# Two-layer binarized 3x3 convolution block in raw Bass: half-image packing into fp16, five engine streams over 32 images, four-slot buffering

A Trainium2 kernel in raw Bass, reviewed for correctness before it was run.

## The reference

~~~python
import numpy as np
import jax
import jax.numpy as jnp
def _softmax(x, axis=-1):
    return jax.nn.softmax(x, axis=axis)
def _gelu(x):
    return jax.nn.gelu(x, approximate=True)
def _silu(x):
    return jax.nn.silu(x)
def _sigmoid(x):
    return jax.nn.sigmoid(x)
def _layernorm(x, axis=-1, eps=1e-5):
    m = jnp.mean(x, axis=axis, keepdims=True)
    v = jnp.var(x, axis=axis, keepdims=True)
    return (x - m) / jnp.sqrt(v + eps)
def _scatter_add(tgt, idx, src, axis=0):
    return tgt.at[idx].add(src)
def _segment_sum(src, seg, n):
    return jax.ops.segment_sum(src, seg, n)
kernel_name = 'mk_conv_seq_d1_conv_nchw256_86b073'
def setup_inputs(seed: int = 0):
    np.random.seed(seed)
    _w = jnp.asarray
    def _rec_inputs():
        import jax
        import jax.numpy as jnp
        _gk = jax.random.key(seed)
        x = -0.0002091 + 1 * jax.random.normal(jax.random.fold_in(_gk, 1), (32, 256, 56, 56), jnp.float32)
        return x
    x = _rec_inputs()
    def _L0_conv_setup():
        import jax, jax.numpy as jnp
        import numpy as np
        EPS = 1e-05
        @jax.custom_vjp
        def binarize(x):
            return jnp.where(x >= 0, 1.0, -1.0).astype(x.dtype)
        def _bin_fwd(x):
            return (binarize(x), x)
        def _bin_bwd(x, g):
            return (g * (jnp.abs(x) <= 1.0).astype(g.dtype),)
        binarize.defvjp(_bin_fwd, _bin_bwd)
        def bconv3x3(x, w, stride=1):
            bx = binarize(x)
            bw = binarize(w)
            return jax.lax.conv_general_dilated(bx, bw, window_strides=(stride, stride), padding=[(1, 1), (1, 1)], dimension_numbers=('NCHW', 'OIHW', 'NCHW'))
        def bn(x, gamma, beta, mean, var):
            inv = gamma / jnp.sqrt(var + EPS)
            return x * inv[None, :, None, None] + (beta - mean * inv)[None, :, None, None]
        def channel_shuffle(x, groups=2):
            b, c, h, w = x.shape
            x = x.reshape(b, groups, c // groups, h, w)
            x = jnp.transpose(x, (0, 2, 1, 3, 4))
            return x.reshape(b, c, h, w)
        def hardtanh(x):
            return jnp.clip(x, -1.0, 1.0)
        key = jax.random.key(seed)
        ks = jax.random.split(key, 13)
        P = 128
        inp = {'x': jax.random.normal(ks[0], (32, 2 * P, 56, 56), jnp.float32), 'w1': jax.random.normal(ks[1], (P, P, 3, 3), jnp.float32) * 0.05, 'w2': jax.random.normal(ks[2], (P, P, 3, 3), jnp.float32) * 0.05, 'bn1_gamma': jax.random.uniform(ks[3], (P,), jnp.float32, 0.5, 1.5), 'bn1_beta': jax.random.normal(ks[4], (P,), jnp.float32) * 0.1, 'bn1_mean': jax.random.normal(ks[5], (P,), jnp.float32), 'bn1_var': jax.random.uniform(ks[6], (P,), jnp.float32, 0.5, 1.5), 'bn2_gamma': jax.random.uniform(ks[7], (P,), jnp.float32, 0.5, 1.5), 'bn2_beta': jax.random.normal(ks[8], (P,), jnp.float32) * 0.1, 'bn2_mean': jax.random.normal(ks[9], (P,), jnp.float32), 'bn2_var': jax.random.uniform(ks[10], (P,), jnp.float32, 0.5, 1.5), 'move0_bias': jax.random.normal(ks[11], (P,), jnp.float32) * 0.01, 'move1_bias': jax.random.normal(ks[12], (P,), jnp.float32) * 0.01}
        return inp
    _L0_conv_all = _L0_conv_setup()
    _L0_conv_in = {k: v for k, v in _L0_conv_all.items() if k in ('w1', 'w2', 'bn1_gamma', 'bn1_beta', 'bn1_mean', 'bn1_var', 'bn2_gamma', 'bn2_beta', 'bn2_mean', 'bn2_var', 'move0_bias', 'move1_bias', )}
    del _L0_conv_all
    return {
        "x": x,
        "L0_conv_w1": _L0_conv_in["w1"],
        "L0_conv_w2": _L0_conv_in["w2"],
        "L0_conv_bn1_gamma": _L0_conv_in["bn1_gamma"],
        "L0_conv_bn1_beta": _L0_conv_in["bn1_beta"],
        "L0_conv_bn1_mean": _L0_conv_in["bn1_mean"],
        "L0_conv_bn1_var": _L0_conv_in["bn1_var"],
        "L0_conv_bn2_gamma": _L0_conv_in["bn2_gamma"],
        "L0_conv_bn2_beta": _L0_conv_in["bn2_beta"],
        "L0_conv_bn2_mean": _L0_conv_in["bn2_mean"],
        "L0_conv_bn2_var": _L0_conv_in["bn2_var"],
        "L0_conv_move0_bias": _L0_conv_in["move0_bias"],
        "L0_conv_move1_bias": _L0_conv_in["move1_bias"],
    }
def reference(x, L0_conv_w1, L0_conv_w2, L0_conv_bn1_gamma, L0_conv_bn1_beta, L0_conv_bn1_mean, L0_conv_bn1_var, L0_conv_bn2_gamma, L0_conv_bn2_beta, L0_conv_bn2_mean, L0_conv_bn2_var, L0_conv_move0_bias, L0_conv_move1_bias):
    import jax
    import jax.numpy as jnp
    def _L0_conv_ref(x, w1, w2, bn1_gamma, bn1_beta, bn1_mean, bn1_var, bn2_gamma, bn2_beta, bn2_mean, bn2_var, move0_bias, move1_bias):
        import jax, jax.numpy as jnp
        import numpy as np
        EPS = 1e-05
        @jax.custom_vjp
        def binarize(x):
            return jnp.where(x >= 0, 1.0, -1.0).astype(x.dtype)
        def _bin_fwd(x):
            return (binarize(x), x)
        def _bin_bwd(x, g):
            return (g * (jnp.abs(x) <= 1.0).astype(g.dtype),)
        binarize.defvjp(_bin_fwd, _bin_bwd)
        def bconv3x3(x, w, stride=1):
            bx = binarize(x)
            bw = binarize(w)
            return jax.lax.conv_general_dilated(bx, bw, window_strides=(stride, stride), padding=[(1, 1), (1, 1)], dimension_numbers=('NCHW', 'OIHW', 'NCHW'))
        def bn(x, gamma, beta, mean, var):
            inv = gamma / jnp.sqrt(var + EPS)
            return x * inv[None, :, None, None] + (beta - mean * inv)[None, :, None, None]
        def channel_shuffle(x, groups=2):
            b, c, h, w = x.shape
            x = x.reshape(b, groups, c // groups, h, w)
            x = jnp.transpose(x, (0, 2, 1, 3, 4))
            return x.reshape(b, c, h, w)
        def hardtanh(x):
            return jnp.clip(x, -1.0, 1.0)
        P = w1.shape[0]
        x_act, x_idle = (x[:, :P], x[:, P:])
        residual = x_act
        out = bn(bconv3x3(x_act, w1, stride=1), bn1_gamma, bn1_beta, bn1_mean, bn1_var)
        out = hardtanh(out + residual)
        x_idle = x_idle + move0_bias[None, :, None, None]
        out = channel_shuffle(jnp.concatenate([out, x_idle], axis=1))
        x_act2, x_idle2 = (out[:, :P], out[:, P:])
        residual = x_act2
        out = bn(bconv3x3(x_act2, w2, stride=1), bn2_gamma, bn2_beta, bn2_mean, bn2_var)
        out = hardtanh(out + residual)
        x_idle2 = x_idle2 + move1_bias[None, :, None, None]
        out = channel_shuffle(jnp.concatenate([out, x_idle2], axis=1))
        return out
    def _gn(v, G=32, eps=1e-5):
        B_, C_, H_, W_ = v.shape
        g = v.reshape(B_, G, C_ // G, H_, W_)
        m = jnp.mean(g, axis=(2, 3, 4), keepdims=True)
        s = jnp.var(g, axis=(2, 3, 4), keepdims=True)
        return ((g - m) / jnp.sqrt(s + eps)).reshape(v.shape)
    def _ln_c(v, eps=1e-6):
        m = jnp.mean(v, axis=1, keepdims=True)
        s = jnp.var(v, axis=1, keepdims=True)
        return (v - m) / jnp.sqrt(s + eps)
    def _ln_t(v, eps=1e-5):
        m = jnp.mean(v, axis=-1, keepdims=True)
        s = jnp.var(v, axis=-1, keepdims=True)
        return (v - m) / jnp.sqrt(s + eps)
    def _to_tokens(v):
        B_, C_, H_, W_ = v.shape
        return v.reshape(B_, C_, H_ * W_).transpose(0, 2, 1)
    def _from_tokens(t, like):
        B_, C_, H_, W_ = like.shape
        return t.transpose(0, 2, 1).reshape(B_, C_, H_, W_)
    x = _L0_conv_ref(x, L0_conv_w1, L0_conv_w2, L0_conv_bn1_gamma, L0_conv_bn1_beta, L0_conv_bn1_mean, L0_conv_bn1_var, L0_conv_bn2_gamma, L0_conv_bn2_beta, L0_conv_bn2_mean, L0_conv_bn2_var, L0_conv_move0_bias, L0_conv_move1_bias)
    return x
_drawn_inputs = setup_inputs
def setup_inputs(seed=0):
    import zlib
    import numpy as np
    out = dict(_drawn_inputs(seed))
    spreads = {}
    factors = {'L0_conv_bn2_beta': 4.816, 'L0_conv_bn2_var': 2.829, 'L0_conv_move1_bias': 8.0}
    for name, (base, spread) in spreads.items():
        noise = np.random.default_rng([zlib.crc32(name.encode()), seed]).standard_normal(out[name].shape)
        drawn = base * np.exp(spread * noise) if base else spread * noise
        out[name] = jnp.asarray(drawn.astype(out[name].dtype))
    for name, factor in factors.items():
        out[name] = (out[name] * factor).astype(out[name].dtype)
    return out
~~~

## The kernel

A first version; none has passed the check yet.

The kernel computes both binary convolutions, batch norms, clips and channel shuffles for 32 images in one pass. The upper and lower halves of each sign image are packed into one fp16 value as (2047·low + up)/2, so each convolution streams half the pixels. ScalarE recovers the low half by rounding, and a matmul with −2047 times the identity removes it from PSUM. The five engines run a software pipeline over images: layer 1 of image n overlaps layer 2 of image n−1 and the finish of image n−2, with hand-written semaphores and four buffer slots.

~~~python
import concourse.bass as bass
from concourse import mybir
from contextlib import ExitStack
IMAGES = 32
P = 128
HALF = P // 2
SIDE = 56
PIX = SIDE * SIDE
TAPS = 9
EPS = 1e-5
RADIX = 2047.0
ROUNDER = 1.5 * 2.0 ** 23
HROWS = SIDE // 2
VROWS = HROWS + 2
PITCH = SIDE + 2
CHUNK_ROWS = 7
CHUNKS = HROWS // CHUNK_ROWS
CHUNK = CHUNK_ROWS * SIDE
BANK = 512
HPIX = HROWS * SIDE
SLOTS = 4
GAMMA, BETA, MEAN, VAR, MOVE0, MOVE1 = 0, 2, 4, 6, 8, 9
def steps(fori):
    yield 0, 0
    yield 0, 1
    with fori(0, IMAGES // SLOTS - 1) as it:
        for c in range(2, 2 + SLOTS):
            yield it, c
    for c in range(2, 2 + SLOTS):
        yield IMAGES // SLOTS - 1, c
def image(it, c):
    if isinstance(it, int) and not 0 <= SLOTS * it + c < IMAGES:
        return None
    return it * SLOTS + c, c % SLOTS, it + c // SLOTS
def binary_block(nc, x, w1, w2, params, out):
    fp32, fp16 = mybir.dt.float32, mybir.dt.float16
    ALU, ACT = mybir.AluOpType, mybir.ActivationFunctionType
    ctx = ExitStack()
    with ctx:
        def sb(name, shape, dt):
            return ctx.enter_context(nc.sbuf_tensor(name, shape, dt))
        def sem(name):
            return ctx.enter_context(nc.semaphore(name))
        act = [sb(f"act{s}", [P, PIX], fp32) for s in range(SLOTS)]
        mix = [sb(f"mix{s}", [P, PIX], fp32) for s in range(SLOTS)]
        idle = [sb(f"idle{s}", [P, PIX], fp32) for s in range(SLOTS)]
        upper = [sb(f"upper{k}", [P, VROWS * SIDE], fp16) for k in (1, 2)]
        lower = [sb(f"lower{k}", [P, VROWS * SIDE], fp16) for k in (1, 2)]
        packed = [sb(f"packed{k}", [P, 2 + VROWS * PITCH + 2], fp16) for k in (1, 2)]
        rounded = [sb(f"rounded{k}", [P, HPIX], fp32) for k in (1, 2)]
        low_conv = [sb(f"low_conv{k}", [P, HPIX], fp16) for k in (1, 2)]
        signs = [sb(f"signs{k}", [P, TAPS * P], fp16) for k in (1, 2)]
        unpack = sb("unpack", [P, P], fp16)
        par = sb("par", [P, 10], fp32)
        t = sb("t", [P, 32], fp32)
        conv = [ctx.enter_context(nc.psum_tensor(f"conv{k}", [P, CHUNKS * BANK], fp32)) for k in (1, 2)]
        raw_w = [act[SLOTS - 1][:, k * TAPS * P:(k + 1) * TAPS * P] for k in (0, 1)]
        sv, ss, sr, sq, inv = (t[:, 2 * k:2 * k + 2] for k in range(5))
        bias, gain, low, high = (t[:, 2 * k:2 * k + 2] for k in range(5, 9))
        shift = t[:, 18:19]
        thresh = t[:, 19:20]
        idle_add = t[:, 20:21]
        mean_inv = t[:, 22:24]
        clip_bias = t[:, 24:26]
        s_par = sem("s_par")
        s_w = sem("s_w")
        s_var = sem("s_var")
        s_sqrt = sem("s_sqrt")
        s_chain = sem("s_chain")
        s_params = sem("s_params")
        s_unpack0 = sem("s_unpack0")
        s_unpack = sem("s_unpack")
        s_signs = sem("s_signs")
        act_in = [sem(f"act_in{s}") for s in range(SLOTS)]
        mix_in = [sem(f"mix_in{s}") for s in range(SLOTS)]
        idle_in = [sem(f"idle_in{s}") for s in range(SLOTS)]
        mix_out = [sem(f"mix_out{s}") for s in range(SLOTS)]
        idle_out = [sem(f"idle_out{s}") for s in range(SLOTS)]
        halves_ready = [sem(f"halves_ready{k}") for k in (1, 2)]
        packed_ready = [sem(f"packed_ready{k}") for k in (1, 2)]
        conv_ready = [sem(f"conv_ready{k}") for k in (1, 2)]
        rounded_ready = [sem(f"rounded_ready{k}") for k in (1, 2)]
        low_ready = [sem(f"low_ready{k}") for k in (1, 2)]
        up_ready = [sem(f"up_ready{k}") for k in (1, 2)]
        low_summed = [sem(f"low_summed{k}") for k in (1, 2)]
        up_summed = [sem(f"up_summed{k}") for k in (1, 2)]
        mix_clipped = sem("mix_clipped")
        idle_clipped = sem("idle_clipped")
        out_clipped = sem("out_clipped")
        idle_final = sem("idle_final")
        out_final = sem("out_final")
        s_begin = sem("s_begin")
        def rows(tile, first, count, pitch=SIDE):
            return tile[:, first * pitch:(first + count) * pitch]
        def bank_view(k):
            return conv[k][:, :].rearrange("p (c n) -> p c n", n=BANK)[:, :, 0:CHUNK]
        def chunk_view(ap):
            return ap.rearrange("p (c n) -> p c n", n=CHUNK)
        block = ctx.enter_context(nc.Block())
        @block.sync
        def _(sp):
            sp.dma_start(par[:, :], params).then_inc(s_par, 16)
            def channels(n, first, count):
                return x[bass.ds(n, 1), first:first + count, :].rearrange("a p n -> (a p) n")
            def load_act(n, slot, turn, reused=True):
                if reused:
                    sp.wait_ge(mix_clipped, n - (SLOTS - 1))
                    sp.wait_ge(idle_clipped, n - (SLOTS - 1))
                sp.dma_start(act[slot][:, :], channels(n, 0, P)).then_inc(act_in[slot], 16)
            def load_idle(n, slot, turn, reused=True):
                if reused:
                    sp.wait_ge(idle_out[slot], turn * 32)
                sp.dma_start(idle[slot][0:HALF, :], channels(n, P + HALF, HALF)).then_inc(idle_in[slot], 16)
            def load_mix(n, slot, turn, reused=True):
                if reused:
                    sp.wait_ge(mix_out[slot], turn * 32)
                sp.dma_start(mix[slot][HALF:P, :], channels(n, P, HALF)).then_inc(mix_in[slot], 16)
            def store(tile, ready, done, n, slot, turn, lanes):
                sp.wait_ge(ready, n + 1)
                for first, channel in lanes:
                    dst = out[bass.ds(n, 1), :, channel, :].rearrange("a j n -> (a j) n")
                    sp.dma_start(dst, tile[slot][first:first + HALF, :]).then_inc(done[slot], 16)
            load_act(*image(0, 0), reused=False)
            for k, w in enumerate((w1, w2)):
                sp.dma_start(raw_w[k], w).then_inc(s_w, 16)
            load_act(*image(0, 1), reused=False)
            load_mix(*image(0, 0), reused=False)
            load_idle(*image(0, 0), reused=False)
            load_idle(*image(0, 1), reused=False)
            for it, c in steps(sp.Fori):
                act_next, mix_next, idle_now, mix_now = (image(it, c + d) for d in (2, 1, -1, -2))
                reused = not (isinstance(it, int) and it == 0)
                if act_next:
                    if not reused and c == 1:
                        sp.wait_ge(s_signs, 1)
                    load_act(*act_next, reused)
                if idle_now:
                    store(idle, idle_final, idle_out, *idle_now, ((0, 3), (HALF, 1)))
                if act_next:
                    load_idle(*act_next, reused)
                if mix_now:
                    store(mix, out_final, mix_out, *mix_now, ((HALF, 2), (0, 0)))
                if mix_next:
                    load_mix(*mix_next, reused)
            for s in range(SLOTS):
                sp.wait_ge(idle_out[s], 32 * (IMAGES // SLOTS))
                sp.wait_ge(mix_out[s], 32 * (IMAGES // SLOTS))
        @block.vector
        def _(dve):
            links = [0]
            def link(ins):
                links[0] += 1
                ins.then_inc(s_chain, 1)
                dve.wait_ge(s_chain, links[0])
            def pack(k, src, thr, n, reused=True):
                if reused:
                    dve.wait_ge(packed_ready[k], n)
                nc.vector.tensor_scalar(rows(upper[k], 1, HROWS + 1), rows(src, 0, HROWS + 1), thr, (RADIX + 1) / 2,
                                        ALU.is_ge, ALU.subtract)
                nc.vector.tensor_scalar(rows(lower[k], 0, HROWS + 1), rows(src, HROWS - 1, HROWS + 1), thr, RADIX,
                                        ALU.is_ge, ALU.mult).then_inc(halves_ready[k], 1)
                dve.wait_ge(halves_ready[k], n + 1)
                if reused:
                    dve.wait_ge(conv_ready[k], n)
                inner = packed[k][:, 2:2 + VROWS * PITCH].rearrange("p (r c) -> p r c", c=PITCH)[:, :, 0:SIDE]
                nc.vector.tensor_tensor(inner, upper[k][:, :].rearrange("p (r c) -> p r c", c=SIDE),
                                        lower[k][:, :].rearrange("p (r c) -> p r c", c=SIDE),
                                        ALU.add).then_inc(packed_ready[k], 1)
            def sum_low(k, tile, n):
                dve.wait_ge(low_ready[k], n + 1)
                nc.vector.scalar_tensor_tensor(out=rows(tile, HROWS, HROWS), in0=low_conv[k][:, :],
                                               scalar=gain[:, k:k + 1], in1=rows(tile, HROWS, HROWS),
                                               op0=ALU.mult, op1=ALU.add).then_inc(low_summed[k], 1)
            def sum_up(k, tile, n):
                dve.wait_ge(up_ready[k], n + 1)
                x_up = chunk_view(rows(tile, 0, HROWS))
                nc.vector.scalar_tensor_tensor(out=x_up, in0=bank_view(k), scalar=gain[:, k:k + 1], in1=x_up,
                                               op0=ALU.mult, op1=ALU.add).then_inc(up_summed[k], 1)
            for k in (0, 1):
                nc.vector.memset(rows(upper[k], 0, 1), -RADIX / 2)
                nc.vector.memset(rows(lower[k], VROWS - 1, 1), RADIX / 2)
                ins = nc.vector.memset(packed[k][:, :], 0.0)
            link(ins)
            dve.wait_ge(s_par, 16)
            nc.vector.tensor_scalar(sv, par[:, VAR:VAR + 2], EPS, None, ALU.add).then_inc(s_var, 1)
            dve.wait_ge(act_in[0], 16)
            pack(0, act[0], 0.0, 0, reused=False)
            dve.wait_ge(s_w, 32)
            for k in (0, 1):
                link(nc.vector.tensor_scalar(signs[k][:, :], raw_w[k], 0.0, 2.0, ALU.is_ge, ALU.mult))
                ins = nc.vector.tensor_scalar(signs[k][:, :], signs[k][:, :], 1.0, None, ALU.subtract)
            ins.then_inc(s_signs, 1)
            dve.wait_ge(s_sqrt, 1)
            link(nc.vector.reciprocal(sr, ss))
            link(nc.vector.tensor_tensor(sq, sv, sr, ALU.mult))
            link(nc.vector.tensor_tensor(sr, ss, sq, ALU.add))
            link(nc.vector.tensor_scalar(sq, sr, 0.5, None, ALU.mult))
            link(nc.vector.reciprocal(sr, sq))
            link(nc.vector.tensor_tensor(inv, par[:, GAMMA:GAMMA + 2], sr, ALU.mult))
            link(nc.vector.tensor_tensor(mean_inv, par[:, MEAN:MEAN + 2], inv, ALU.mult))
            link(nc.vector.tensor_tensor(bias, par[:, BETA:BETA + 2], mean_inv, ALU.subtract))
            link(nc.vector.tensor_scalar(gain, inv, 2.0, None, ALU.mult))
            link(nc.vector.tensor_copy(shift[0:HALF, :], bias[0:HALF, 0:1]))
            link(nc.vector.tensor_copy(shift[HALF:P, :], par[HALF:P, MOVE0:MOVE0 + 1]))
            link(nc.vector.tensor_scalar(thresh, shift, -1.0, None, ALU.mult))
            link(nc.vector.tensor_copy(clip_bias[:, 0:1], bias[:, 0:1]))
            link(nc.vector.tensor_tensor(clip_bias[:, 1:2], bias[:, 1:2], shift, ALU.add))
            link(nc.vector.tensor_scalar(low, clip_bias, -1.0, -1.0, ALU.mult, ALU.add))
            link(nc.vector.tensor_scalar(high, clip_bias, -1.0, 1.0, ALU.mult, ALU.add))
            link(nc.vector.tensor_tensor(idle_add[0:HALF, :], par[0:HALF, MOVE0:MOVE0 + 1],
                                         par[0:HALF, MOVE1:MOVE1 + 1], ALU.add))
            nc.vector.tensor_tensor(idle_add[HALF:P, :], bias[HALF:P, 0:1], par[HALF:P, MOVE1:MOVE1 + 1],
                                    ALU.add).then_inc(s_params, 1)
            dve.wait_ge(s_params, 1)
            for it, c in steps(dve.Fori):
                now, before, last, ahead = (image(it, c + d) for d in (0, -1, -2, 1))
                if last:
                    sum_low(1, mix[last[1]], last[0])
                if before:
                    n, slot, turn = before
                    dve.wait_ge(mix_in[slot], turn * 16 + 16)
                    dve.wait_ge(mix_clipped, n + 1)
                    pack(1, mix[slot], thresh, n, reused=last is not None)
                if last:
                    sum_up(1, mix[last[1]], last[0])
                if ahead:
                    n, slot, turn = ahead
                    dve.wait_ge(act_in[slot], turn * 16 + 16)
                    pack(0, act[slot], 0.0, n)
                if now:
                    sum_low(0, act[now[1]], now[0])
                    sum_up(0, act[now[1]], now[0])
        @block.tensor
        def _(pe):
            def taps(k, first, count):
                for tap in range(first, first + count):
                    kh, kw = divmod(tap, 3)
                    for chunk in range(CHUNKS):
                        at = 2 + (chunk * CHUNK_ROWS + kh) * PITCH + kw - 1
                        window = packed[k][:, at:at + CHUNK_ROWS * PITCH].rearrange("p (r c) -> p r c", c=PITCH)
                        ins = nc.tensor.matmul(conv[k][:, chunk * BANK:chunk * BANK + CHUNK],
                                               signs[k][:, tap * P:(tap + 1) * P], window[:, :, 0:SIDE],
                                               start=(tap == 0), stop=(tap == TAPS - 1))
                return ins
            def take_off(k, n):
                pe.wait_ge(low_ready[k], n + 1)
                for chunk in range(CHUNKS):
                    ins = nc.tensor.matmul(conv[k][:, chunk * BANK:chunk * BANK + CHUNK], unpack[:, :],
                                           low_conv[k][:, chunk * CHUNK:(chunk + 1) * CHUNK],
                                           start=False, stop=True, skip_group_check=True)
                ins.then_inc(up_ready[k], 1)
            pe.wait_ge(s_signs, 1)
            pe.wait_ge(s_unpack, 1)
            for it, c in steps(pe.Fori):
                now, before, last = (image(it, c - d) for d in range(3))
                if now:
                    n = now[0]
                    pe.wait_ge(packed_ready[0], n + 1)
                    if before:
                        pe.wait_ge(up_summed[0], n)
                    taps(0, 0, 5)
                if last:
                    take_off(1, last[0])
                if now:
                    taps(0, 5, TAPS - 5).then_inc(conv_ready[0], 1)
                if before:
                    n = before[0]
                    pe.wait_ge(packed_ready[1], n + 1)
                    if last:
                        pe.wait_ge(up_summed[1], n)
                    taps(1, 0, 6)
                if now:
                    take_off(0, now[0])
                if before:
                    taps(1, 6, TAPS - 6).then_inc(conv_ready[1], 1)
        @block.scalar
        def _(act_engine):
            act_engine.wait_ge(s_var, 1)
            nc.scalar.activation(ss, sv, ACT.Sqrt).then_inc(s_sqrt, 1)
            act_engine.wait_ge(s_params, 1)
            def round_low(k, n):
                act_engine.wait_ge(conv_ready[k], n + 1)
                nc.scalar.activation(chunk_view(rounded[k][:, :]), bank_view(k), ACT.Copy, bias=ROUNDER,
                                     scale=1.0 / RADIX).then_inc(rounded_ready[k], 1)
            def narrow_low(k, n, reused):
                act_engine.wait_ge(rounded_ready[k], n + 1)
                if reused:
                    act_engine.wait_ge(low_summed[k], n)
                    act_engine.wait_ge(up_ready[k], n)
                nc.scalar.activation(low_conv[k][:, :], rounded[k][:, :], ACT.Copy, bias=-ROUNDER,
                                     scale=1.0).then_inc(low_ready[k], 1)
            for it, c in steps(act_engine.Fori):
                now, before, last = (image(it, c - d) for d in range(3))
                if now:
                    round_low(0, now[0])
                    narrow_low(0, now[0], before)
                if before:
                    n, slot, turn = before
                    act_engine.wait_ge(idle_in[slot], turn * 16 + 16)
                    act_engine.wait_ge(idle_clipped, n + 1)
                    nc.scalar.activation(idle[slot][:, :], idle[slot][:, :], ACT.Identity,
                                         bias=idle_add).then_inc(idle_final, 1)
                if last:
                    n, slot, turn = last
                    act_engine.wait_ge(out_clipped, n + 1)
                    nc.scalar.activation(mix[slot][:, :], mix[slot][:, :], ACT.Identity,
                                         bias=clip_bias[:, 1:2]).then_inc(out_final, 1)
                if before:
                    round_low(1, before[0])
                    narrow_low(1, before[0], last)
        @block.gpsimd
        def _(pool):
            nc.gpsimd.memset(unpack[:, :], 0.0).then_inc(s_unpack0, 1)
            pool.wait_ge(s_unpack0, 1)
            nc.gpsimd.affine_select(out=unpack[:, :], in_=unpack[:, :], compare_op=ALU.not_equal, fill=-RADIX,
                                    base=0, pattern=[[-1, P]], channel_multiplier=1).then_inc(s_unpack, 1)
            pool.wait_ge(s_params, 1)
            def begin():
                pool.sem_inc(s_begin, 1)
            for it, c in steps(pool.Fori):
                now, before, last = (image(it, c - d) for d in range(3))
                if last:
                    n, slot, turn = last
                    pool.wait_ge(idle_clipped, n + 2 if before else n + 1)
                    pool.wait_ge(low_summed[1], n + 1)
                    pool.wait_ge(up_summed[1], n + 1)
                    begin()
                    nc.gpsimd.tensor_scalar(mix[slot][:, :], mix[slot][:, :], high[:, 1:2], low[:, 1:2],
                                            ALU.min, ALU.max).then_inc(out_clipped, 1)
                if now:
                    n, slot, turn = now
                    pool.wait_ge(low_summed[0], n + 1)
                    pool.wait_ge(up_summed[0], n + 1)
                    if before and not last:
                        pool.wait_ge(idle_clipped, n)
                    pool.wait_ge(mix_out[slot], turn * 32)
                    begin()
                    nc.gpsimd.tensor_scalar(mix[slot][0:HALF, :], act[slot][0:HALF, :], high[0:HALF, 0:1],
                                            low[0:HALF, 0:1], ALU.min, ALU.max).then_inc(mix_clipped, 1)
                    pool.wait_ge(idle_out[slot], turn * 32)
                    pool.wait_ge(mix_clipped, n + 1)
                    begin()
                    nc.gpsimd.tensor_scalar(idle[slot][HALF:P, :], act[slot][HALF:P, :], high[HALF:P, 0:1],
                                            low[HALF:P, 0:1], ALU.min, ALU.max).then_inc(idle_clipped, 1)
def kernel(x, L0_conv_w1, L0_conv_w2, L0_conv_bn1_gamma, L0_conv_bn1_beta, L0_conv_bn1_mean, L0_conv_bn1_var,
           L0_conv_bn2_gamma, L0_conv_bn2_beta, L0_conv_bn2_mean, L0_conv_bn2_var, L0_conv_move0_bias,
           L0_conv_move1_bias):
    import numpy as np
    import concourse.bacc as bacc
    from concourse.bass_utils import run_bass_kernel_spmd
    even, odd = np.arange(0, P, 2), np.arange(1, P, 2)
    order = np.concatenate([even, odd])
    a = [np.asarray(v) for v in (L0_conv_bn1_gamma, L0_conv_bn2_gamma, L0_conv_bn1_beta, L0_conv_bn2_beta,
                                 L0_conv_bn1_mean, L0_conv_bn2_mean, L0_conv_bn1_var, L0_conv_bn2_var)]
    for k in (1, 3, 5, 7):
        a[k] = a[k][order]
    move0, move1 = np.asarray(L0_conv_move0_bias), np.asarray(L0_conv_move1_bias)
    a += [np.concatenate([move0[HALF:], move0[:HALF]]), move1[np.concatenate([odd, even])]]
    arrays = {
        "x": np.ascontiguousarray(np.asarray(x)).reshape(IMAGES, 2 * P, PIX),
        "w1": np.ascontiguousarray(np.asarray(L0_conv_w1).transpose(1, 2, 3, 0)).reshape(P, TAPS * P),
        "w2": np.ascontiguousarray(np.asarray(L0_conv_w2)[order][:, order].transpose(1, 2, 3, 0)).reshape(P, TAPS * P),
        "params": np.ascontiguousarray(np.stack(a, axis=1)),
    }
    nc = bacc.Bacc("TRN2", target_bir_lowering=False, num_devices=1)
    aps = {n: nc.dram_tensor(n, v.shape, mybir.dt.float32, kind="ExternalInput").ap() for n, v in arrays.items()}
    out = nc.dram_tensor("out", (IMAGES, HALF, 4, PIX), mybir.dt.float32, kind="ExternalOutput").ap()
    binary_block(nc, aps["x"], aps["w1"], aps["w2"], aps["params"], out)
    r = run_bass_kernel_spmd(nc, [arrays], core_ids=[0])
    return r.results[0]["out"].reshape(IMAGES, 2 * P, SIDE, SIDE)
~~~

## The check

The check is the build for the chip, then a run in the instruction-level simulator with its race detector on. The run must end, and the outputs must be finite and agree with the reference within bounds. The ways it can end:

A. it passes
B. a data race: two accesses to the same memory (SBUF, PSUM or DRAM) that nothing orders, a PSUM bank conflict among them
C. a semaphore race: a wait that different increments can meet, or an increment or clear that is not ordered with a wait and can change what the wait sees
D. deadlock or hang: instructions wait on each other for ever, whether the build finds the cycle, the simulator stops, or the run times out
E. NaN or inf turns up in an output or on the way
F. wrong values: finite, but they differ from the reference by more than the check allows
G. a read of memory that was never written or still holds another tile's data, or an access out of bounds
H. the build refuses the kernel: no space, an operand or instruction that the hardware rules do not allow, or a check of the builder such as low-precision accumulation
I. the chip stops the program with an error

## The review, before the run

**Packing numerics.** `upper` is −1024 or −1023 and `lower` is 0 or 2047, so sums are ±1023 or ±1024. The halo rows `-RADIX / 2` and `RADIX / 2` give ±1023.5 and ±0.5. All are exact in fp16. A partial sum stays below 1152·1024 ≈ 1.18M in steps of 0.5, exact in fp32. Every tap count is a multiple of 128, so conv/2 is an integer, borders included. The upper half disturbs the rounding by at most 576/2047 = 0.28 < 0.5. `low_conv` is at most 576, exact in fp16.

**Indices.** The last window starts at 2+23·58+1 = 1337 and ends at 1743, inside 1744. Columns 56 and 57 and both ends stay zero from the memset. Upper rows are images −1..28 and lower rows 27..56, as the halos need. `order`, the MOVE0/MOVE1 permutations and output lanes 0, 2, 1, 3 match both shuffles.

**Space.** SBUF comes to about 194,800 bytes per partition, under the roughly 208 KiB usable on the Trainium skill's SBUF page. PSUM is 2×4 banks, all eight. Each chunk has its own bank, so four open groups never clear each other's bits.

**PSUM `conv[k]`.**
- PE starts image n after `pe.wait_ge(up_summed[k], n)`, so the DVE read of n−1 is over.
- ScalarE reads after `conv_ready`. `take_off` waits for `low_ready`, which follows `rounded_ready`. DVE reads after `up_ready`.
- No two engines meet in one bank.

**`rounded`.** `round_low` has no direct wait on the previous `narrow_low`. The order is transitive: low_ready → take_off → up_ready → up_summed → next taps → conv_ready.

**`low_conv`.** It is rewritten after `low_summed` and `up_ready` reach n. Both readers are covered.

**`packed`, `upper`, `lower`.** These are guarded by `packed_ready` ≥ n, `halves_ready` ≥ n+1 and `conv_ready` ≥ n. An increment on the second DVE instruction covers the first because DVE is a strict FIFO.

**`act`.** The load for n waits for `mix_clipped` and `idle_clipped` ≥ n−3, meaning image n−4 is consumed. Slot 3 holds raw weights first, and its load waits for `s_signs`.

**`mix`, `idle`.** Both the DMA load and the Pool write wait for `turn * 32`, two stores of 16. No later store can add to that count early, because it depends on the refill. The final waits are 256 = 8·32.

**Trips.** Steps are 0, 1, then 7·4, then 4, so 0..33. In the dynamic loop the largest index is 24+7 = 31. At step 32 Pool waits for `idle_clipped` ≥ 32, and at step 33 for n+1 = 32. Both are reached.

**Deadlock, steady step s.**
- PE's `take_off(1, s-2)` needs ScalarE's step s−1.
- DVE's `sum_up(1, s-2)` needs that PE item. `pack(0, s+1)` needs `conv_ready[0]` = s+1, issued before PE waits for `packed[1]`.
- `take_off(0, s)` needs ScalarE's first item of step s.
- Pool finishes `last` before it waits for `now`. SP in step s waits only on work that needs SP steps up to s−1.
- No cycle was found, and the prologue cases also close.

**Uninitialised reads.** Both halves of `mix` and `idle` are filled before full-tile use. `bank_view` reads only 392 written columns. All used columns of `t` are linked.

**Numerics against the reference.** Thresholding against −shift instead of adding the bias can flip a sign only within about 1e-6 of zero. Across 6.4M elements that is well under one expected flip. Sqrt is refined by a Newton step.

**Least trust.** The builder's acceptance of a few forms deserves it. `channels` merges `(a p)` over a partial slice where the size-1 dimension's stride is 256·PIX, not 128·PIX. The matmul takes a [P,7,56] window into a [P,392] output. `Copy` carries a float bias of `ROUNDER`. Waits take register expressions. Nothing in the code shows any of these to be illegal. Next is whether the race detector accepts the transitive orderings.

Chances: A 0.63, B 0.10, C 0.03, D 0.04, E 0.01, F 0.06, G 0.02, H 0.10, I 0.01.

Forecast: A.

## The result

The version passed the check.

## Why

No earlier try and no run with a part left out is shown. The pass settles that the whole works; the reasons for each place below come from the code.

**Packing.** `upper` is −1024 or −1023 and `lower` is 0 or 2047, so an inner packed value is (2047·l + u)/2 with l, u = ±1. Halo rows filled with `-RADIX / 2` and `RADIX / 2` make u or l zero. After nine taps PSUM holds (2047·L + U)/2, below 2^21 in half steps, so fp32 holds it exactly. `scale=1.0 / RADIX` gives L/2 + U/4094. L is a sum of a multiple of 128 signs, so L/2 is an integer, and |U| ≤ 1152 keeps the disturbance under 0.29. Adding and removing `ROUNDER` therefore yields L/2. The −2047 diagonal of `unpack` takes it off, and the doubled `gain` serves both halves. A radix of 1151 or less could push the disturbance past one half. A radix of 4095 could not be held exactly in the fp16 `unpack`.

**PSUM.** Each chunk has its own bank, and `take_off` uses `start=False`, so it adds to the finished sum. With `start=True` it would have replaced the sum by −2047·L/2. The next image's first matmul waits for `pe.wait_ge(up_summed[0], n)`, or the `[1]` form, so DVE has finished reading. Without that wait PE could overwrite banks DVE still reads (not run).

**Reuse of `act`.** Image n reuses the slot of image n−4. `sp.wait_ge(mix_clipped, n - (SLOTS - 1))` and its twin need n−3 increments, which means image n−4 is clipped. Pool clips only after both DVE sums, so DVE is done too. A bound of n−4 would by itself be one image short; here SP's `store` of `idle` in the step before has already waited for `idle_final` of image n−4, which follows that image's clips, so SP's program order also covers the slot (not run). Slot 3 first holds the raw weights, and the load of image 3 waits for `s_signs`.

**Reuse of `mix` and `idle`.** One store is two DMAs, 32 increments. Both the refill and the Pool write wait for `turn * 32`. The eighth store cannot start before the slot has been refilled, so counts cannot mix. The last waits are 256.

**Last trips.** Steps are 0, 1, seven loop trips of four, then 30 to 33. At step 32 Pool waits for `idle_clipped` ≥ 30 + 2 = 32. At step 33 `before` is absent, so it waits for 31 + 1 = 32. A plain `n + 2` there would ask for 33 of 32 increments and hang (not run).

**Edges.** The last window ends at 1743 of 1744. The `packed` memset supplies columns 56, 57 and both ends. Without it the windows would read unwritten bytes (not run).

**Transitive orders.** `round_low` has no direct wait for the earlier `narrow_low`. The chain is low_ready, up_ready, up_summed, conv_ready. The first instruction of `pack` has no increment of its own; the second, later in the same queue, carries it. The race detector accepted both.

The evidence does not settle how many second-layer signs, if any, differ from the reference, nor how much margin the values have.

## On a chip

No run on a chip is shown. The round trip through `ROUNDER` needs ScalarE to round `scale * in + bias` to nearest in fp32; the Trainium skill's ScalarE activation page reports a measured single-rounding multiply-add for scale and bias, though nothing shown tests it with this `Copy` and this bias. Completion order of unsignalled Vector instructions, as in `pack`, also rests here on the simulator's pass and on in-order execution.

## The review in hindsight

The forecast was right. What decided it was working each guard out as a count: "meaning image n−4 is consumed", 256 = 8·32, and the waits of 32 at steps 32 and 33. It also followed the rounding bound 0.28 < 0.5 to its end rather than trusting the packing trick, and traced the one buffer without a direct guard, `rounded`, through its full chain.

It put least trust in builder forms such as the `(a p)` merge, the [P,7,56] window into a [P,392] output and the float bias on `Copy`. The pass shows that all were accepted.

Two small gaps did no harm. It never mentions `s_begin`, which Pool increments 96 times and nobody waits on, nor the total of 51 semaphores. Its sign-flip estimate covers 6.4M elements without saying which. That is the clipped half of `mix`; on the idle half, comparing x with −b agrees in sign with the rounded x + b, so no flip is possible there.

## What to carry to other kernels

In a hand-synchronised pipeline, write each reuse guard as "count needed = images consumed" and evaluate it at the first reuse, inside the loop and at the last drained steps, where a wait can exceed all increments there will ever be. For a buffer without a direct guard, name every link of the chain that orders it. When two values are packed into one number, check the largest sum, the parity, the halo values and each constant's exactness in its dtype.
